# MoE phase: router-logit evacuation from PSUM, and ordering of the down-weight split and the first hidden-tile transposes

A Trainium2 kernel in raw Bass, reviewed for correctness before it was run.

## The reference

~~~python
import numpy as np
import jax
import jax.numpy as jnp
def _softmax(x, axis=-1):
    return jax.nn.softmax(x, axis=axis)
def _gelu(x):
    return jax.nn.gelu(x, approximate=True)
def _silu(x):
    return jax.nn.silu(x)
def _sigmoid(x):
    return jax.nn.sigmoid(x)
def _layernorm(x, axis=-1, eps=1e-05):
    m = jnp.mean(x, axis=axis, keepdims=True)
    v = jnp.var(x, axis=axis, keepdims=True)
    return (x - m) / jnp.sqrt(v + eps)
def _scatter_add(tgt, idx, src, axis=0):
    return tgt.at[idx].add(src)
def _segment_sum(src, seg, n):
    return jax.ops.segment_sum(src, seg, n)
kernel_name = 'mk_flamingo_gated_d2_seqx_r8_bb069c'
def setup_inputs(seed: int=0):
    np.random.seed(seed)
    _w = jnp.asarray
    def _rec_inputs():
        import jax
        import jax.numpy as jnp
        _rk = jax.random.key(seed)
        x = -0.0003929 + 0.9999 * jax.random.normal(jax.random.fold_in(_rk, 1), (16, 64, 512), jnp.float32)
        _lenS = 64 - jax.random.randint(jax.random.fold_in(_rk, 7), (16,), 0, max(1, 64 // 4) + 1, jnp.int32)
        _lenS2 = 64 - jax.random.randint(jax.random.fold_in(_rk, 8), (16,), 0, max(1, 64 // 4) + 1, jnp.int32)
        _ctx_4096P = jax.random.normal(jax.random.fold_in(_rk, 11), (16, 16, 512), jnp.float32)
        _ctx_4096c = jax.random.dirichlet(jax.random.fold_in(_rk, 511), 0.3 * jnp.ones((16,), jnp.float32), (16, 64))
        _ctx_4096t = jnp.einsum('bsk,bkd->bsd', _ctx_4096c, _ctx_4096P)
        _ctx_4096t = _ctx_4096t * jax.lax.rsqrt(jnp.mean(jnp.square(_ctx_4096t)) + 1e-12) * 0.953939
        ctx_4096 = 2.81802e-05 + 1.00001 * (_ctx_4096t + 0.3 * jax.random.normal(jax.random.fold_in(_rk, 611), (16, 64, 512), jnp.float32))
        pos_BxS2 = jnp.broadcast_to(jnp.arange(64, dtype=jnp.int32), (16, 64))
        _validS = jnp.arange(64)[None, :] < _lenS[:, None]
        _validS2 = jnp.arange(64)[None, :] < _lenS2[:, None]
        _causal = jnp.tril(jnp.ones((64, 64), dtype=bool))
        mask_BxSxS2_ik0 = jnp.where(jnp.broadcast_to(_validS2[:, None, :], (16, 64, 64)), 0, 1).astype(jnp.int32)
        mask_1x1xSxS2_ff0 = jnp.where(jnp.ones((1, 1, 64, 64), dtype=bool), 0.0, -1000000000.0).astype(jnp.float32)
        _g = jax.random.normal(jax.random.fold_in(_rk, 9001), (2, 2), jnp.float32)
        _g = jnp.sign(_g) * jnp.maximum(jnp.abs(_g), 1.0) + (_g == 0) * 1.0
        g_xattn = _g[0]
        g_ffn = _g[1]
        return (x, ctx_4096, pos_BxS2, mask_BxSxS2_ik0, mask_1x1xSxS2_ff0, g_xattn, g_ffn)
    x, ctx_4096, pos_BxS2, mask_BxSxS2_ik0, mask_1x1xSxS2_ff0, g_xattn, g_ffn = _rec_inputs()
    def _L0_xattn_setup():
        import jax, jax.numpy as jnp
        import numpy as np
        B, S, E = (2, 256, 512)
        H, KVH, D = (32, 8, 128)
        GROUPS = H // KVH
        MAX_POS = 512
        ROPE_THETA = 10000.0
        def _rope_tables(max_pos, dim, theta):
            inv_freq = 1.0 / theta ** (jnp.arange(0, dim, 2, dtype=jnp.float32) / dim)
            t = jnp.arange(max_pos, dtype=jnp.float32)
            freqs = jnp.einsum('i,j->ij', t, inv_freq)
            emb = jnp.concatenate([freqs, freqs], axis=-1)
            return (jnp.cos(emb), jnp.sin(emb))
        def _rotate_half(x):
            x1, x2 = (x[..., :x.shape[-1] // 2], x[..., x.shape[-1] // 2:])
            return jnp.concatenate([-x2, x1], axis=-1)
        key = jax.random.key(seed)
        ks = jax.random.split(key, 8)
        scale_w = 1.0 / np.sqrt(E)
        query = jax.random.normal(ks[0], (B, S, E), dtype=jnp.float32)
        k_in = jax.random.normal(ks[1], (B, S, E), dtype=jnp.float32)
        v_in = jax.random.normal(ks[2], (B, S, E), dtype=jnp.float32)
        position_ids = jnp.broadcast_to(jnp.arange(S, dtype=jnp.int64), (B, S))
        src_mask = jnp.tril(jnp.ones((S, S), dtype=jnp.int32))
        src_mask = jnp.broadcast_to(src_mask, (B, S, S))
        Wq = jax.random.normal(ks[3], (E, H * D), dtype=jnp.float32) * scale_w
        Wk = jax.random.normal(ks[4], (E, KVH * D), dtype=jnp.float32) * scale_w
        Wv = jax.random.normal(ks[5], (E, KVH * D), dtype=jnp.float32) * scale_w
        Wo = jax.random.normal(ks[6], (H * D, E), dtype=jnp.float32) * scale_w
        return {'query': query, 'key': k_in, 'value': v_in, 'position_ids': position_ids, 'src_mask': src_mask, 'Wq': Wq, 'Wk': Wk, 'Wv': Wv, 'Wo': Wo}
    _L0_xattn_all = _L0_xattn_setup()
    _L0_xattn_in = {k: v for k, v in _L0_xattn_all.items() if k in ('Wq', 'Wk', 'Wv', 'Wo')}
    del _L0_xattn_all
    def _L0_ffn_setup():
        import jax, jax.numpy as jnp
        import numpy as np
        NUM_EXPERTS = 16
        TOP_K = 2
        INTER = 56
        key = jax.random.key(seed)
        k1, k2, k3, k4, k5 = jax.random.split(key, 5)
        B, S, H = (4, 256, 512)
        scale = 0.02
        return {'hid': jax.random.normal(k1, (B, S, H), dtype=jnp.float32), 'gate_w': jax.random.normal(k2, (NUM_EXPERTS, H), dtype=jnp.float32) * scale, 'u': jax.random.normal(k3, (NUM_EXPERTS * INTER, H), dtype=jnp.float32) * scale, 'g': jax.random.normal(k4, (NUM_EXPERTS * INTER, H), dtype=jnp.float32) * scale, 'd': jax.random.normal(k5, (H, NUM_EXPERTS * INTER), dtype=jnp.float32) * scale}
    _L0_ffn_all = _L0_ffn_setup()
    _L0_ffn_in = {k: v for k, v in _L0_ffn_all.items() if k in ('gate_w', 'u', 'g', 'd')}
    del _L0_ffn_all
    def _L1_xattn_setup():
        import jax, jax.numpy as jnp
        import numpy as np
        B, Q, K, D = (1, 128, 6404, 512)
        H, KVH, HD = (32, 8, 128)
        GROUPS = H // KVH
        EPS = 1e-05
        def _rmsnorm(x, w):
            xf = x.astype(jnp.float32)
            var = jnp.mean(xf * xf, axis=-1, keepdims=True)
            return (xf * jax.lax.rsqrt(var + EPS)).astype(x.dtype) * w
        key = jax.random.key(seed)
        ks = jax.random.split(key, 8)
        s = 0.02
        return {'hidden_states': jax.random.normal(ks[0], (B, Q, D), jnp.float32), 'cross_attention_states': jax.random.normal(ks[1], (B, K, D), jnp.float32), 'attention_mask': jnp.zeros((B, 1, Q, K), jnp.float32), 'Wq': jax.random.normal(ks[2], (H * HD, D), jnp.float32) * s, 'Wk': jax.random.normal(ks[3], (KVH * HD, D), jnp.float32) * s, 'Wv': jax.random.normal(ks[4], (KVH * HD, D), jnp.float32) * s, 'Wo': jax.random.normal(ks[5], (D, H * HD), jnp.float32) * s, 'q_norm_w': jnp.ones((HD,), jnp.float32), 'k_norm_w': jnp.ones((HD,), jnp.float32)}
    _L1_xattn_all = _L1_xattn_setup()
    _L1_xattn_in = {k: v for k, v in _L1_xattn_all.items() if k in ('Wq', 'Wk', 'Wv', 'Wo', 'q_norm_w', 'k_norm_w')}
    del _L1_xattn_all
    def _L1_ffn_setup():
        import jax, jax.numpy as jnp
        import numpy as np
        LORA_R = 16
        SCALE = 16.0 / np.sqrt(16.0)
        NUM_EXPERTS = 4
        TOP_K = 2
        IN_F = 512
        OUT_F = 512
        key = jax.random.key(seed)
        k_x, k_a, k_b, k_r = jax.random.split(key, 4)
        x = jax.random.normal(k_x, (2, 256, IN_F), dtype=jnp.float32)
        A = jax.random.normal(k_a, (NUM_EXPERTS, LORA_R, IN_F), dtype=jnp.float32) * (1.0 / np.sqrt(IN_F))
        B = jax.random.normal(k_b, (NUM_EXPERTS, OUT_F, LORA_R), dtype=jnp.float32) * 0.02
        Wr = jax.random.normal(k_r, (NUM_EXPERTS, IN_F), dtype=jnp.float32) * 0.02
        return {'x': x, 'A': A, 'B': B, 'Wr': Wr}
    _L1_ffn_all = _L1_ffn_setup()
    _L1_ffn_in = {k: v for k, v in _L1_ffn_all.items() if k in ('A', 'B', 'Wr')}
    del _L1_ffn_all
    return {'x': x, 'ctx_4096': ctx_4096, 'pos_BxS2': pos_BxS2, 'mask_BxSxS2_ik0': mask_BxSxS2_ik0, 'mask_1x1xSxS2_ff0': mask_1x1xSxS2_ff0, 'g_xattn': g_xattn, 'g_ffn': g_ffn, 'L0_xattn_Wq': _L0_xattn_in['Wq'], 'L0_xattn_Wk': _L0_xattn_in['Wk'], 'L0_xattn_Wv': _L0_xattn_in['Wv'], 'L0_xattn_Wo': _L0_xattn_in['Wo'], 'L0_ffn_gate_w': _L0_ffn_in['gate_w'], 'L0_ffn_u': _L0_ffn_in['u'], 'L0_ffn_g': _L0_ffn_in['g'], 'L0_ffn_d': _L0_ffn_in['d'], 'L1_xattn_Wq': _L1_xattn_in['Wq'], 'L1_xattn_Wk': _L1_xattn_in['Wk'], 'L1_xattn_Wv': _L1_xattn_in['Wv'], 'L1_xattn_Wo': _L1_xattn_in['Wo'], 'L1_xattn_q_norm_w': _L1_xattn_in['q_norm_w'], 'L1_xattn_k_norm_w': _L1_xattn_in['k_norm_w'], 'L1_ffn_A': _L1_ffn_in['A'], 'L1_ffn_B': _L1_ffn_in['B'], 'L1_ffn_Wr': _L1_ffn_in['Wr']}
def reference(x, ctx_4096, pos_BxS2, mask_BxSxS2_ik0, mask_1x1xSxS2_ff0, g_xattn, g_ffn, L0_xattn_Wq, L0_xattn_Wk, L0_xattn_Wv, L0_xattn_Wo, L0_ffn_gate_w, L0_ffn_u, L0_ffn_g, L0_ffn_d, L1_xattn_Wq, L1_xattn_Wk, L1_xattn_Wv, L1_xattn_Wo, L1_xattn_q_norm_w, L1_xattn_k_norm_w, L1_ffn_A, L1_ffn_B, L1_ffn_Wr):
    import jax
    import jax.numpy as jnp
    def _L0_xattn_ref(query, key, value, position_ids, src_mask, Wq, Wk, Wv, Wo):
        import jax, jax.numpy as jnp
        import numpy as np
        B, S, E = (2, 256, 512)
        H, KVH, D = (32, 8, 128)
        GROUPS = H // KVH
        MAX_POS = 512
        ROPE_THETA = 10000.0
        def _rope_tables(max_pos, dim, theta):
            inv_freq = 1.0 / theta ** (jnp.arange(0, dim, 2, dtype=jnp.float32) / dim)
            t = jnp.arange(max_pos, dtype=jnp.float32)
            freqs = jnp.einsum('i,j->ij', t, inv_freq)
            emb = jnp.concatenate([freqs, freqs], axis=-1)
            return (jnp.cos(emb), jnp.sin(emb))
        def _rotate_half(x):
            x1, x2 = (x[..., :x.shape[-1] // 2], x[..., x.shape[-1] // 2:])
            return jnp.concatenate([-x2, x1], axis=-1)
        nb, q_len, _ = query.shape
        q = (query @ Wq).reshape(nb, q_len, H, D).transpose(0, 2, 1, 3)
        k = (key @ Wk).reshape(nb, q_len, KVH, D).transpose(0, 2, 1, 3)
        v = (value @ Wv).reshape(nb, q_len, KVH, D).transpose(0, 2, 1, 3)
        cos_t, sin_t = _rope_tables(MAX_POS, D, ROPE_THETA)
        cos = cos_t[position_ids][:, None]
        sin = sin_t[position_ids][:, None]
        q = q * cos + _rotate_half(q) * sin
        k = k * cos + _rotate_half(k) * sin
        k = jnp.repeat(k, GROUPS, axis=1)
        v = jnp.repeat(v, GROUPS, axis=1)
        scores = jnp.einsum('bhqd,bhkd->bhqk', q, k) / jnp.sqrt(jnp.float32(D))
        mask = src_mask[:, None]
        scores = jnp.where(mask == 0, jnp.float32(-1000000000.0), scores)
        attn = jax.nn.softmax(scores, axis=-1)
        x = jnp.einsum('bhqk,bhkd->bhqd', attn, v)
        x = x.transpose(0, 2, 1, 3).reshape(nb, q_len, H * D)
        return x @ Wo
    def _L0_ffn_ref(hid, gate_w, u, g, d):
        import jax, jax.numpy as jnp
        import numpy as np
        NUM_EXPERTS = 16
        TOP_K = 2
        INTER = 56
        B, S, H = hid.shape
        x = hid.reshape(-1, H)
        bs = x.shape[0]
        logits = x @ gate_w.T
        probs = jax.nn.softmax(logits.astype(jnp.float32), axis=-1)
        vals, idx = jax.lax.top_k(probs, TOP_K)
        vals = vals / jnp.sum(vals, axis=-1, keepdims=True)
        rows = jnp.arange(bs)[:, None]
        w = jnp.zeros((bs, NUM_EXPERTS), dtype=jnp.float32).at[rows, idx].set(vals)
        w = w.astype(x.dtype)
        gate_out = (x @ g.T).reshape(bs, NUM_EXPERTS, INTER)
        up_out = (x @ u.T).reshape(bs, NUM_EXPERTS, INTER)
        h = jax.nn.silu(gate_out) * up_out
        d_r = d.reshape(H, NUM_EXPERTS, INTER)
        out = jnp.einsum('bei,hei,be->bh', h, d_r, w)
        return out.reshape(B, S, H)
    def _L1_xattn_ref(hidden_states, cross_attention_states, attention_mask, Wq, Wk, Wv, Wo, q_norm_w, k_norm_w):
        import jax, jax.numpy as jnp
        import numpy as np
        B, Q, K, D = (1, 128, 6404, 512)
        H, KVH, HD = (32, 8, 128)
        GROUPS = H // KVH
        EPS = 1e-05
        def _rmsnorm(x, w):
            xf = x.astype(jnp.float32)
            var = jnp.mean(xf * xf, axis=-1, keepdims=True)
            return (xf * jax.lax.rsqrt(var + EPS)).astype(x.dtype) * w
        bsz, q_len, _ = hidden_states.shape
        kv_len = cross_attention_states.shape[1]
        q = (hidden_states @ Wq.T).reshape(bsz, q_len, H, HD).transpose(0, 2, 1, 3)
        k = (cross_attention_states @ Wk.T).reshape(bsz, kv_len, KVH, HD).transpose(0, 2, 1, 3)
        v = (cross_attention_states @ Wv.T).reshape(bsz, kv_len, KVH, HD).transpose(0, 2, 1, 3)
        q = _rmsnorm(q, q_norm_w)
        k = jnp.repeat(k, GROUPS, axis=1)
        v = jnp.repeat(v, GROUPS, axis=1)
        k = _rmsnorm(k, k_norm_w)
        scale = 1.0 / np.sqrt(HD)
        scores = jnp.einsum('bhqd,bhkd->bhqk', q, k) * scale
        scores = scores + attention_mask[:, :, :, :kv_len]
        probs = jax.nn.softmax(scores.astype(jnp.float32), axis=-1).astype(q.dtype)
        out = jnp.einsum('bhqk,bhkd->bhqd', probs, v)
        out = out.transpose(0, 2, 1, 3).reshape(bsz, q_len, H * HD)
        return out @ Wo.T
    def _L1_ffn_ref(x, A, B, Wr):
        import jax, jax.numpy as jnp
        import numpy as np
        LORA_R = 16
        SCALE = 16.0 / np.sqrt(16.0)
        NUM_EXPERTS = 4
        TOP_K = 2
        IN_F = 512
        OUT_F = 512
        orig_shape = x.shape
        flat = x.reshape(-1, orig_shape[-1])
        logits = flat @ Wr.T
        topk_vals, topk_idx = jax.lax.top_k(logits, TOP_K)
        T = flat.shape[0]
        neg_inf = jnp.finfo(logits.dtype).min
        sparse = jnp.full_like(logits, neg_inf)
        rows = jnp.arange(T)[:, None]
        sparse = sparse.at[rows, topk_idx].set(topk_vals)
        gates = jax.nn.softmax(sparse, axis=-1)
        mid = jnp.einsum('tf,erf->ter', flat, A)
        all_deltas = jnp.einsum('ter,eor->teo', mid, B) * SCALE
        delta = jnp.sum(gates[:, :, None] * all_deltas, axis=1)
        return delta.reshape(*orig_shape[:-1], -1)
    x = x + jnp.tanh(g_xattn[0]) * _L0_xattn_ref(_layernorm(x, axis=-1), ctx_4096, ctx_4096, pos_BxS2, mask_BxSxS2_ik0, L0_xattn_Wq, L0_xattn_Wk, L0_xattn_Wv, L0_xattn_Wo)
    x = x + jnp.tanh(g_ffn[0]) * _L0_ffn_ref(_layernorm(x, axis=-1), L0_ffn_gate_w, L0_ffn_u, L0_ffn_g, L0_ffn_d)
    x = x + jnp.tanh(g_xattn[1]) * _L1_xattn_ref(_layernorm(x, axis=-1), ctx_4096, mask_1x1xSxS2_ff0, L1_xattn_Wq, L1_xattn_Wk, L1_xattn_Wv, L1_xattn_Wo, L1_xattn_q_norm_w, L1_xattn_k_norm_w)
    x = x + jnp.tanh(g_ffn[1]) * _L1_ffn_ref(_layernorm(x, axis=-1), L1_ffn_A, L1_ffn_B, L1_ffn_Wr)
    return x
_drawn_inputs = setup_inputs
def setup_inputs(seed=0):
    import zlib
    import numpy as np
    out = dict(_drawn_inputs(seed))
    spreads = {'g_ffn': (-1.0, 0.6), 'L1_xattn_q_norm_w': (1.0, 0.6), 'L1_xattn_k_norm_w': (1.0, 0.6)}
    factors = {'L0_ffn_gate_w': 8.0, 'L0_ffn_u': 8.0, 'L0_ffn_g': 8.0, 'L0_ffn_d': 8.0}
    for name, (base, spread) in spreads.items():
        noise = np.random.default_rng([zlib.crc32(name.encode()), seed]).standard_normal(out[name].shape)
        drawn = base * np.exp(spread * noise) if base else spread * noise
        out[name] = jnp.asarray(drawn.astype(out[name].dtype))
    for name, factor in factors.items():
        out[name] = (out[name] * factor).astype(out[name].dtype)
    return out
~~~

## The kernel before

This version failed with a data race:

~~~text
PsumBankConflict: PSUM bank conflict (core 0): DVE READ(ps_q0) and the earlier Activation READ(ps_q0) both use PSUM bank 0, partitions 0-31, and nothing orders them: the earlier instruction is Activation instruction #318 and engine DVE is only synchronized with Activation instructions through #317. Two engines may not access one 2048-byte PSUM bank within the same 32-partition quadrant at the same time, reads included and whether or not their bytes overlap (here partitions 0-127 on Activation and 0-127 on DVE): the bank is one single-ported RAM per partition and the hardware does not arbitrate. On trn2 the NEFF runs to completion and NRT reports TRAINIUM_NC_ERROR_TYPE_PSUM_COLLISION (NRT_EXEC_COMPLETED_WITH_ERR, code 1004), a colliding read can return corrupted data and a colliding Activation or DVE write is mostly dropped; measured for every pairing of a PE write, an Activation read or write and a DVE read or write in one block, clean across quadrants and across banks. Order the two with a semaphore wait, or put them on different banks. (neuron-cc's scheduler fences such pairs, in a pass concourse does not run; Tile serializes the accesses to each PSUM bank.)
Prior Instruction I-1559 : ACT Activation wait:S[moe_g_done]>=1 out=[dt.float32@sg_set:[[896, 128], [1, 448]]] in=[dt.float32@ps_q0_set+16:[[512, 128], [1, 448]], dt.float32@zero_b_set:[[1, 128], [1, 1]], 1, 0] func=ActivationFunctionType.Silu  update:S[moe_silu]++1
[cut]
~~~

Parts that the change does not touch are left out, as marked.

~~~python
from contextlib import ExitStack
import concourse.bass as bass
import numpy as np
from concourse import mybir
P = 128
B, S, E = 16, 64, 512
T = B * S
NT = T // P
KC = E // P
H, G, D = 32, 8, 128
J = H // G
GB = 4
NB = G // GB
BW = GB * D
HALF = T // 2
PAIRS = NT // 2
JS = J * S
SC = PAIRS * JS
QB = 32
NQ = SC // QB
MAX_POS, THETA = 512, 10000.0
NX, INTER = 16, 56
FI = NX * INTER
FT = FI // P
FH = FI // 2
XH = NX // 2
RG = NX + FI
LX, LR, LO = 4, 16, 512
LM = LX * LR
LORA_SCALE = 16.0 / float(np.sqrt(16.0))
EPS = 1e-5
Q_SCALE = float(1.0 / np.sqrt(D))
MASKED = -1.0e30
BIG = 3.0e38
TAKEN, NO_MATCH = 3.3e38, 3.2e38
F32 = mybir.dt.float32
FR = mybir.dt.float32r
I32 = mybir.dt.int32
ALU = mybir.AluOpType
ACT = mybir.ActivationFunctionType
AX = mybir.AxisListType.X
# ... lines 42 to 46 left out
def build(nc, x, ctx_t, pos, mask0, mask1, gate_in, wq0, wq1, wk0, wk1, wv0, wv1, wo0, wo1, up_t, rglu_t, down_t,
# ... lines 48 to 50 left out
    class Stage:
        def __init__(self, name, again=None, earlier=None):
            self.name, self.made, self.earlier = name, again.made if again else {}, earlier or {}
        def __getitem__(self, what):
            if what not in self.made:
                self.made[what] = stack.enter_context(nc.semaphore(f"{self.name}_{what}"))
# ... lines 57 to 59 left out
    def alloc(where, *buffers):
        return [where.enter_context(nc.sbuf_tensor(n, shape, dt)) for n, shape, dt in buffers]
    with stack:
        ps_q = [stack.enter_context(nc.psum_tensor(f"ps_q{i}", [P, 512], F32)) for i in range(2)]
        ps_s = stack.enter_context(nc.psum_tensor("ps_s", [P, SC], F32))
        ps_b = [stack.enter_context(nc.psum_tensor(f"ps_b{i}", [P, 512], F32)) for i in range(4)]
# ... lines 66 to 81 left out
        kT_dram = nc.dram_tensor("kT_spill", [2, G, P, T], F32, kind="Internal").ap()
        v_hi_dram = nc.dram_tensor("v_hi_spill", [2, G, P, T], F32, kind="Internal").ap()
        v_lo_dram = nc.dram_tensor("v_lo_spill", [2, G, P, T], F32, kind="Internal").ap()
# ... lines 85 to 89 left out
        with ExitStack() as a:
            d_raw, = alloc(a, ("d_raw", [P, FT, E], F32))
        with ExitStack() as a:
            wo_last_lo, = alloc(a, ("wo_last_lo", [P, J, E], FR))
# ... lines 94 to 118 left out
        with ExitStack() as a:
            _, sg, gu, hid = alloc(
                a, ("pad_gated", [P, 4, KC, P], F32), ("sg", [P, 2, FH], F32), ("gu", [P, 2, FH], F32),
                ("hid", [P, FI], F32))
        with ExitStack() as a:
            a_raw, b_raw, a_mean, gate_l = alloc(
# ... lines 125 to 128 left out
        with ExitStack() as here:
# ... lines 130 to 140 left out
            with ExitStack() as a:
                q_t1, q_t2 = alloc(a, ("q_t1", [P, 2, HALF], F32), ("q_t2", [P, 2, HALF], F32))
            q_sq, _ = alloc(here, ("q_sq", [P, J, HALF], F32), ("pad_router", [P, 2 * KC * NX], F32))
            mx_a, mx_c, sm_a, sm_c, p_rec = alloc(
                here, ("mx_a", [P, NQ], F32), ("mx_c", [P, NQ], F32), ("sm_a", [P, NQ], F32),
                ("sm_c", [P, NQ], F32), ("p_rec", [P, NQ], F32))
        with ExitStack() as here:
            dT_hi, dT_lo, _, uT_hi, uT_lo, hdT_hi, hdT_lo = alloc(
                here, ("dT_hi", [P, FT, E], FR), ("dT_lo", [P, FT, E], FR), ("pad_up", [P, T], F32), ("uT_hi", [P, KC, FI], FR),
                ("uT_lo", [P, KC, FI], FR), ("hdT_hi", [P, FT, P], FR), ("hdT_lo", [P, FT, P], FR))
            (x_lg, x_th, x_at, x_rep, x_w, x_top, x_two, x_mid, half_less) = alloc(
                here, ("x_lg", [P, 2, NX], F32), ("x_th", [P, 2, NX], F32), ("x_at", [P, 2, NX], F32), ("x_rep", [P, 2, NX], F32),
                ("x_w", [P, 2, NX], F32), ("x_top", [P, 2, 8], F32), ("x_two", [P, 2, 8], F32), ("x_mid", [P, 2], F32), ("half_less", [P, 1], F32))
            alloc(here, ("pad_moe", [P, 576 + 704 - 10 * NX - 35], F32))
            gT_hi, gT_lo = alloc(here, ("gT_hi", [P, KC, RG], FR), ("gT_lo", [P, KC, RG], FR))
        offset0 = mask_i.bitcast(F32)
# ... lines 157 to 160 left out
        for per_unit, names in ((1, "scored s_turned s_masked mx_part s_max s_shifted p_exp sm_part sm_all p_rec "
                                    "p_normed p_turned p_hi p_lo"),
                                (J, "q_done q_rot o_done o_hi o_lo y_done y_added")):
            for name in names.split():
                att_signals[name] = per_unit * units
        ln_signals = {"sd": 2, "rs": 2} | dict.fromkeys(("stats", "moments", "normed", "transposed", "hi", "lo"), NT)
        att = [Stage("att")]
        att.append(Stage("att", att[0], att_signals))
        lns = [Stage("ln")]
        for n in range(1, 4):
            lns.append(Stage("ln", lns[0], {k: n * v for k, v in ln_signals.items()}))
        moe, lora = Stage("moe"), Stage("lora")
        xt = x.flatten_outer_dims().rearrange("(i p) e -> p i e", p=P)
        ot = out.flatten_outer_dims().rearrange("(i p) e -> p i e", p=P)
        WQ, WK, WV, WO = [wq0, wq1], [wk0, wk1], [wv0, wv1], [wo0, wo1]
# ... lines 176 to 190 left out
        HALVES = ((0, PAIRS), (PAIRS, NT))
# ... lines 192 to 212 left out
        def ln_turn(pe, c, i):
            pe.wait_ge(*c("normed", i + 1))
            if i >= 2:
                pe.wait_ge(*c("lo", i - 1))
            for k in range(KC):
                last = nc.tensor.transpose(ps_h[i % 2][:, k * P:(k + 1) * P], ln_buf[:, i % 2, k * P:(k + 1) * P], ident[:, :])
            last.then_inc(c["transposed"], 1)
        def ln_high(act, c, i):
            act.wait_ge(*c("transposed", i + 1))
            nc.scalar.activation(hT_hi[:, :, i * P:(i + 1) * P], ps_h[i % 2].rearrange("p (k t) -> p k t", k=KC),
                                 ACT.Copy).then_inc(c["hi"], 1)
        def ln_low(dve, c, i):
            dve.wait_ge(*c("hi", i + 1))
            nc.vector.tensor_tensor(hT_lo[:, :, i * P:(i + 1) * P], ps_h[i % 2].rearrange("p (k t) -> p k t", k=KC),
                                    hT_hi[:, :, i * P:(i + 1) * P].bitcast(F32), ALU.subtract).then_inc(c["lo"], 1)
        def ln_second(dve, c, beside):
            for i in range(PAIRS, PAIRS + 2):
# ... lines 230 to 235 left out
        BLOCKS = (("v", 0, 0), ("k", 0, 0), ("v", 1, 0), ("k", 1, 0), ("v", 0, 1), ("k", 0, 1), ("k", 1, 1), ("v", 1, 1))
        LATE = len(BLOCKS) - 1
        LATE_VALUES = 2 * NB - 1
        VALUE_BLOCKS = [n for n, (kind, lay, cb) in enumerate(BLOCKS) if kind == "v"]
        KEY_SPILLS = (0, GB, GB + 2, 2 * GB + 2, 2 * GB + 4)
        WARM = 20
        kv_banks = [ps_q[0], ps_q[1], ps_b[0], ps_b[1]]
        def prep_sync(sp):
            c = prep
# ... lines 245 to 289 left out
        def prep_act(act):
# ... lines 291 to 294 left out
            for m in range(2 * KC):
                k, half = m % KC, m // KC
                if half == 0:
                    act.wait_ge(kv[f"first{k}"], 16)
                    nc.scalar.activation(kw_hi[0][:, k, :], kw_raw[0][:, k, :], ACT.Copy).then_inc(kv["w_hi"], 1)
                act.wait_ge(c[f"ctx{m}"], 16)
                own = slice(half * HALF, (half + 1) * HALF)
                nc.scalar.activation(cT_hi[:, k, own], c_raw[:, k, own], ACT.Copy).then_inc(c["ctx_hi"], 1)
        def tables_pe(pe, h):
            c = prep
# ... lines 305 to 312 left out
        def tables_act(act, h):
            for kind in range(2):
                act.wait_ge(prep["tables_t"], 2 * h + kind + 1)
                nc.scalar.activation((cos_q, sin_q)[kind][:, h * HALF:(h + 1) * HALF], ps_b[2 + kind][:, :], ACT.Copy).then_inc(prep["tables"], 1)
        def kv_sync_load(sp, n):
            kind, lay, cb = BLOCKS[n]
            sp.dma_start(kw_raw[n % 2][:, :, :], (WV if kind == "v" else WK)[lay][cb]).then_inc(kv[f"raw{n % 2}"], 16)
        def kv_split_wait(eng, n):
            eng.wait_ge(kv["w_hi"], 4 * (n + 1))
            if n:
                eng.wait_ge(kv["w_lo"], 4 * n)
            else:
                eng.wait_ge(kv["w0_lo"], 4)
# ... lines 326 to 345 left out
        LATE_PARTS = ((0, 4), (4, 6), (6, NT - 1), (NT - 1, NT))
        LATE_SPILLS = 16 * 2 * NT
# ... lines 348 to 403 left out
        def kv_pe(pe):
# ... lines 405 to 408 left out
            for k in range(KC):
                parts = (("hi", "hi"), ("hi", "lo"), ("lo", "hi"))
                for ctx_part, w_part in parts:
                    if (ctx_part, w_part) == ("hi", "hi"):
                        pe.wait_ge(c["w_hi"], k + 1)
                        pe.wait_ge(prep["ctx_hi"], k + 1)
                    elif w_part == "lo":
                        pe.wait_ge(c["w0_lo"], k + 1)
                    else:
# ... lines 418 to 453 left out
        def kv_stage_keys(act, cb, i):
# ... lines 455 to 458 left out
            nc.scalar.activation(kT_st[:, :, i * P:(i + 1) * P], ps_b[2 + i % 2].rearrange("p (g t) -> p g t", g=GB),
                                 ACT.Copy).then_inc(c["k_staged1"], 1)
        def kv_values_hi(act, n, i):
            c = kv
            v = VALUE_BLOCKS.index(n)
            act.wait_ge(c["tile"], NT * n + i + 1)
            if i == 0 and v:
                act.wait_ge(c["v_spilled"], 16 * 2 * GB * v)
            nc.scalar.activation(vs_hi[:, i, :], kv_bank(n, i)[:, :], ACT.Copy).then_inc(c["v_hi"], 1)
        def kv_values_lo(dve, n, i):
            c = kv
# ... lines 470 to 473 left out
        def kv_act(act):
            c = kv
            def weights_hi(n):
# ... lines 477 to 480 left out
                for k in range(KC):
                    nc.scalar.activation(kw_hi[w][:, k, :], kw_raw[w][:, k, :], ACT.Copy).then_inc(c["w_hi"], 1)
            def key_norm(cb, n, i):
                act.wait_ge(c["tile"], NT * n + i + 1)
# ... lines 485 to 516 left out
        def kv_pool(pool):
            c = kv
            def weights_lo(n, k):
                w = n % 2
                pool.wait_ge(c["w_hi"], 4 * n + k + 1)
                nc.gpsimd.tensor_tensor(kw_lo[w][:, k, :], kw_raw[w][:, k, :], kw_hi[w][:, k, :].bitcast(F32),
                                        ALU.subtract).then_inc(c["w_lo"], 1)
            for n in range(LATE):
                kind, lay, cb = BLOCKS[n]
# ... lines 526 to 596 left out
        def att_wq_high(act, lay, g, j):
            c = att[lay]
            act.wait_ge(*c("wq_in", 16 * (g + 1)))
            if not (isinstance(g, int) and g == 0):
                act.wait_ge(*c("q_done", 8 * g - J + j + 1))
            nc.scalar.activation(wq_hi[:, :, j * D:(j + 1) * D], wq_raw[:, :, j * D:(j + 1) * D], ACT.Copy).then_inc(c["wq_hi"], 1)
        def att_wq_low(pool, lay, g, j):
            c = att[lay]
# ... lines 605 to 647 left out
        def att_sync(sp, lay):
# ... lines 649 to 661 left out
            else:
                sp.wait_ge(moe["u_done"], 2 * NT)
            load_k(0, 0)
            load_k(0, 1)
# ... lines 666 to 678 left out
            else:
                load_v(0)
                sp.wait_ge(moe["down"], NT)
                lora_load(sp)
            if lay:
# ... lines 684 to 706 left out
        LN_BESIDE = {0: (), 1: (0, 1), 2: (2, 3), 3: ()}
# ... lines 708 to 722 left out
        def query_bank(lay, h, j):
            return ps_q[(h + 1 + j) % 2 if lay else j % 2]
        def out_bank(u, t):
            late = isinstance(u, int) and u in (2 * G - 3, 2 * G - 2) and t == PAIRS - 1
            return ps_q[u % 2] if late else ps_b[t]
        def sums_bank(h):
            return ps_q[(h + 1) % 2]
        def att_pe(pe, lay, beside):
            c = att[lay]
# ... lines 732 to 759 left out
            def score(u, h, g):
# ... lines 761 to 764 left out
                elif lay:
                    pe.wait_ge(*lns[2]("lo", NT))
                for t in range(PAIRS):
                    for par in range(2):
# ... lines 769 to 797 left out
            def project_out(u, h, g, t):
# ... lines 799 to 804 left out
                for j in range(J):
                    hi, lo = wo_parts(lay, g, j)
                    last = three(out_bank(u, t)[:, :], o_hi[:, t, j, :], o_lo[:, t, j, :], hi, lo, j == 0, j == J - 1)
                last.then_inc(c["y_done"], 1)
            def step(g, h, do_project, do_score, do_finish, next_wq):
# ... lines 810 to 872 left out
            if lay == 0:
                pe.wait_ge(*lns[0]("lo", NT))
            else:
                pe.wait_ge(*lns[2]("lo", PAIRS))
            att_steps(pe, step)
            last = 2 * G - 1
# ... lines 879 to 908 left out
        def att_act(act, lay, beside):
            c = att[lay]
            def wo_high(g, j):
                act.wait_ge(*c("wo_in", 16 * (g + 1)))
                if not (isinstance(g, int) and g in (0, G - 1)):
                    act.wait_ge(*c("y_done", 8 * g))
                nc.scalar.activation(wo_parts(lay, g, j)[0], wo_raw[:, j, :], ACT.Copy).then_inc(c["wo_hi"], 1)
            def queries(u, h, j):
                act.wait_ge(*c("q_done", 4 * u + j + 1))
# ... lines 918 to 920 left out
                nc.scalar.activation(q_sq[:, j, :], bank[:, :], ACT.Square).then_inc(c["q_sq"], 1)
                nc.scalar.activation(qT[:, h, j, :], bank[:, :], ACT.Copy, scale=qk_w[:, 0:1]).then_inc(c["q_rot"], 1)
            def norms(u):
                act.wait_ge(*c("ssq_all", u + 1))
# ... lines 925 to 929 left out
            def last_sums(u):
                act.wait_ge(*c("ssq_t", u + 1))
                sums_of = r_t.rearrange("p (n q) -> p n q", q=QB)
                for k in range(4):
                    for qh in range(2):
                        src = 2 * (k // 2) + qh
                        last = nc.scalar.activation(r_s[k * QB:(k + 1) * QB, qh * NQ // 2:(qh + 1) * NQ // 2],
                                                    sums_of[src * QB:(src + 1) * QB, :, 0], ACT.Copy)
                last.then_inc(c["ssq_all"], 1)
            def exponentials(u):
# ... lines 940 to 942 left out
            def probs_high(u):
                act.wait_ge(*c("p_turned", u + 1))
                if not (isinstance(u, int) and u == 0):
                    act.wait_ge(*c("o_done", 4 * u))
                nc.scalar.activation(p_hi[:, :], pT[:, :], ACT.Copy).then_inc(c["p_hi"], 1)
            def out_high(u, n):
                half, par = divmod(n, 2)
# ... lines 950 to 952 left out
                nc.scalar.activation(o_hi[:, 2 * half:2 * half + 2, :, par * S:(par + 1) * S],
                                     ps_b[n].rearrange("p (t j q) -> p t j q", t=2, j=J), ACT.Copy).then_inc(c["o_hi"], 1)
            def step(g, h, do_project, do_score, do_finish, next_wq):
                uq, us, up = 2 * g + h, 2 * g + h - 1, 2 * g + h - 2
# ... lines 957 to 1046 left out
        def att_pool(pool, lay):
            c = att[lay]
            def wo_low(g, j):
                pool.wait_ge(*c("wo_hi", 4 * g + j + 1))
                hi, lo = wo_parts(lay, g, j)
                nc.gpsimd.tensor_tensor(lo, wo_raw[:, j, :], hi.bitcast(F32), ALU.subtract).then_inc(c["wo_lo"], 1)
            def rotate(u, h, j):
                pool.wait_ge(*c("q_read", 4 * u + j + 1))
# ... lines 1055 to 1133 left out
        def att_dve(dve, lay, beside):
            c = att[lay]
            def rotate(u, h, j):
# ... lines 1137 to 1143 left out
                half = D // 2
                nc.vector.tensor_tensor(q_t1[:, j % 2, :], ps_q[j % 2][:, :], cos_q[:, tok], ALU.mult).then_inc(c["q_cos"], 1)
                nc.vector.tensor_tensor(q_t2[0:half, j % 2, :], ps_q[j % 2][half:D, :], sin_q[half:D, tok], ALU.mult).then_inc(c["q_cos"], 1)
                nc.vector.tensor_tensor(q_t2[half:D, j % 2, :], ps_q[j % 2][0:half, :], sin_q[0:half, tok], ALU.mult).then_inc(c["q_read"], 1)
            def turn_scores(u, h):
                dve.wait_ge(*c("scored", u + 1))
# ... lines 1150 to 1302 left out
            if lay:
                dve.wait_ge(*c("qk_in", 16))
                nc.vector.tensor_tensor(qk_w[:, :], qk_in[:, 0:1], qk_in[:, 1:2], ALU.mult).then_inc(c["qk_w"], 1)
                ln_stat(dve, lns[2], NT - 1, lambda i: (moe["x_added"], i + 1))
                ln_rs(dve, lns[2], 1)
                ln_second(dve, lns[2], lambda i: None)
# ... lines 1309 to 1375 left out
            ln_norm(dve, ln, 0)
            ln_norm(dve, ln, 1)
            ln_stat(dve, ln, PAIRS, added)
            ln_norm(dve, ln, 2)
            ln_norm(dve, ln, 3)
            ln_low(dve, ln, 0)
            ln_low(dve, ln, 1)
            for t in (1, 2):
                add_output(last, 1, t)
                ln_stat(dve, ln, PAIRS + t, added)
            add_output(last, 1, 3)
            ln_low(dve, ln, 2)
            ln_low(dve, ln, 3)
            ln_stat(dve, ln, PAIRS + 3, added)
        def moe_load_g(sp):
            sp.dma_start(g_raw[:, :, :], rglu_t).then_inc(moe["g_in"], 16)
        def moe_sync(sp):
            c = moe
            sp.wait_ge(*att[0]("y_done", 4 * (2 * G - 2)))
            sp.dma_start(u_raw[:, :, :], up_t).then_inc(c["u_in"], 16)
            sp.wait_ge(*att[0]("y_done", 4 * 2 * G))
            sp.dma_start(d_raw[:, :, :], down_t).then_inc(c["d_in"], 16)
            sp.wait_ge(c["w_hi"], len(splits))
            sp.wait_ge(c["w_lo"], len(splits))
            att_load_wq(sp, 1, 0)
        def last_hidden(hT, n0, n1):
            return hT[:, n0 // 4, HALF + n0 % 4 * P:HALF + (n0 % 4 + n1 - n0) * P].rearrange("p (n t) -> p n t", t=P)
        splits = ([(w, n) for w in "gu" for n in range(4)] + [(w, n) for w in "gu" for n in range(4, FT)]
                  + [("d", n) for n in range(FT)])
        GU_SPLITS = {("g", 0): 4, ("u", 0): 8, ("g", 1): 11, ("u", 1): 14}
        SPLITS = {(0, -1): (0, 1, 2, 3), (1, -1): (4, 5, 6, 7), (1, 0): (8, 9), (1, 1): (10, 11), (1, 2): (12,), (1, 3): (13,)}
        def split_parts(m):
            w, n = splits[m]
            raw, hi, lo = {"g": (g_raw, gT_hi, gT_lo), "u": (u_raw, uT_hi, uT_lo), "d": (d_raw, dT_hi, dT_lo)}[w]
            if w == "d":
                return raw[:, n, :], hi[:, n, :], lo[:, n, :]
            own = slice(n * P, (n + 1) * P)
            if w == "g":
                own = slice(NX + n * P if n else 0, NX + (n + 1) * P)
            return raw[:, :, own], hi[:, :, own], lo[:, :, own]
        def split_high(act, m):
            w, n = splits[m]
            if n == 0:
                act.wait_ge(moe[f"{w}_in"], 16)
            if m == 0:
                act.wait_ge(*att[0]("scored", 2 * G))
            if (w, n) == ("u", 0):
                act.wait_ge(*att[0]("o_done", 4 * 2 * G))
            if (w, n) == ("d", 0):
                act.wait_ge(*att[0]("y_done", 4 * 2 * G))
            raw, hi, lo = split_parts(m)
            nc.scalar.activation(hi, raw, ACT.Copy).then_inc(moe["w_hi"], 1)
        def split_low(pool, m):
            pool.wait_ge(moe["w_hi"], m + 1)
            raw, hi, lo = split_parts(m)
            nc.gpsimd.tensor_tensor(lo, raw, hi.bitcast(F32), ALU.subtract).then_inc(moe["w_lo"], 1)
        def moe_beside_pe(h, t):
            pass
        def moe_beside_act(h, t):
            for m in SPLITS[h, t]:
                split_high(nc.scalar, m)
        def moe_beside_dve(h, t):
            pass
        def moe_pe(pe):
            c = moe
            def up(i, r, half, between=None):
                if i > 0:
                    pe.wait_ge(c["gu"], 2 * i + half - 1)
                if half == 0:
                    pe.wait_ge(*lns[1]("lo", i + 1))
                for bank, hi, lo, name in ((ps_q[half], gT_hi, gT_lo, "g_done"), (ps_b[half], uT_hi, uT_lo, "u_done")):
                    if i == 0:
                        pe.wait_ge(c["w_lo"], GU_SPLITS[name[0], half])
                        if name == "u_done":
                            pe.wait_ge(*att[0]("y_added", (2 * G - 1) * PAIRS + half + 1))
                    elif name == "g_done" and half == 0:
                        pe.wait_ge(c["x_lg"], i)
                    cols = slice(half * FH, (half + 1) * FH) if name == "u_done" else slice(half * (NX + FH), NX + (half + 1) * FH)
                    for k in range(KC):
                        tok = slice(i * P, (i + 1) * P)
                        last = three(bank[:, 0:cols.stop - cols.start], hT_hi[:, k, tok], hT_lo[:, k, tok], hi[:, k, cols], lo[:, k, cols], k == 0, k == KC - 1)
                    last.then_inc(c[name], 1)
                    if between and name == "g_done":
                        between()
            def hidden_parts(i, n):
                if isinstance(i, int) and i == NT - 1:
                    return last_hidden(hT_hi, n, n + 1)[:, 0, :], last_hidden(hT_lo, n, n + 1)[:, 0, :]
                return hdT_hi[:, n, :], hdT_lo[:, n, :]
            def hidden_t(i):
                pe.wait_ge(c["hid"], 2 * i + 2)
                if not (isinstance(i, int) and i == 0):
                    pe.wait_ge(c["hdT_lo"], 2 * i)
                for n in range(FT):
                    last = nc.tensor.transpose(ps_h[n // 4][:, (n % 4) * P:(n % 4 + 1) * P], hid[:, n * P:(n + 1) * P], ident[:, :])
                last.then_inc(c["hid_t"], 1)
            def down(i, r, between=None):
                pe.wait_ge(c["hdT_lo"], 2 * i + 2)
                if not (isinstance(i, int) and i < 2):
                    pe.wait_ge(c["x_added"], i - 1)
                for n in range(FT):
                    h_hi, h_lo = hidden_parts(i, n)
                    last = three(ps_b[2 + r][:, :], h_hi, h_lo, dT_hi[:, n, :], dT_lo[:, n, :], n == 0, n == FT - 1)
                    if between and n == FT // 2:
                        between()
                last.then_inc(c["down"], 1)
            def tile(i, r):
                up(i, r, 0)
                hidden_t(i - 1)
                up(i, r, 1)
                down(i - 1, 1 - r)
            def turns(i):
                ln_turn(pe, lns[1], i)
                ln_turn(pe, lns[1], i + 1)
            pe.wait_ge(*att[0]("y_added", (2 * G - 1) * PAIRS))
            up(0, 0, 0)
            turns(PAIRS)
            up(0, 0, 1)
            turns(PAIRS + 2)
            up(1, 1, 0)
            hidden_t(0)
            up(1, 1, 1)
            pe.wait_ge(*att[0]("y_added", 2 * G * PAIRS))
            pe.wait_ge(c["w_lo"], len(splits))
            down(0, 0)
            for i in range(2, NT - 1):
                tile(i, i % 2)
            up(NT - 1, 1, 0)
            hidden_t(NT - 2)
            def first_turns():
                pe.wait_ge(c["hdT_lo"], 2 * (NT - 1))
                ln_turn(pe, lns[2], 0)
                ln_turn(pe, lns[2], 1)
            def last_hidden_t():
                pe.wait_ge(*lns[2]("lo", PAIRS))
                hidden_t(NT - 1)
            up(NT - 1, 1, 1, first_turns)
            ln_turn(pe, lns[2], 2)
            ln_turn(pe, lns[2], 3)
            down(NT - 2, 0, last_hidden_t)
            down(NT - 1, 1)
        def moe_act(act):
            c = moe
            def tanh(i, r):
                act.wait_ge(c["x_mid"], i + 1)
                nc.scalar.activation(x_th[:, r, :], x_lg[:, r, :], ACT.Tanh, bias=x_mid[:, r:r + 1]).then_inc(c["x_th"], 1)
            def silu(i, half):
                act.wait_ge(c["g_done"], 2 * i + half + 1)
                if not (isinstance(i, int) and i == 0):
                    act.wait_ge(c["gu"], 2 * i + half - 1)
                own = slice(NX, NX + FH) if half == 0 else slice(0, FH)
                nc.scalar.activation(sg[:, half, :], ps_q[half][:, own], ACT.Silu, bias=zero_b[:, 0:1]).then_inc(c["silu"], 1)
            def hidden_hi(i):
                for b, (n0, n1) in enumerate(((0, 4), (4, FT))):
                    act.wait_ge(c["hid_t"], i + 1)
                    own_home = isinstance(i, int) and i == NT - 1
                    if not (isinstance(i, int) and i in (0, NT - 1)):
                        act.wait_ge(c["down"], i)
                    nc.scalar.activation(last_hidden(hT_hi, n0, n1) if own_home else hdT_hi[:, n0:n1, :], ps_h[b][:, 0:(n1 - n0) * P].rearrange("p (n t) -> p n t", t=P),
                                         ACT.Copy).then_inc(c["hdT_hi"], 1)
            def tile(i, r):
                silu(i, 0)
                tanh(i, r)
                hidden_hi(i - 1)
                silu(i, 1)
            ln_sd(act, lns[1], 1)
            act.wait_ge(c["w_lo"], GU_SPLITS["g", 1])
            silu(0, 0)
            tanh(0, 0)
            ln_high(act, lns[1], PAIRS)
            ln_high(act, lns[1], PAIRS + 1)
            silu(0, 1)
            for m in (14, 15):
                split_high(act, m)
            ln_high(act, lns[1], PAIRS + 2)
            ln_high(act, lns[1], PAIRS + 3)
            for m in range(16, len(splits)):
                split_high(act, m)
            for i in range(1, NT - 1):
                tile(i, i % 2)
            silu(NT - 1, 0)
            tanh(NT - 1, 1)
            ln_sd(act, lns[2], 0)
            hidden_hi(NT - 2)
            silu(NT - 1, 1)
            for i in range(PAIRS):
                ln_high(act, lns[2], i)
            hidden_hi(NT - 1)
            for j in range(J):
                att_wq_high(act, 1, 0, j)
            ln_sd(act, lns[2], 1)
        def moe_pool(pool):
            c = moe
            for m in range(2 * FT):
                split_low(pool, m)
            def weigh(i, r, half):
                if half == 0:
                    pool.wait_ge(c["x_w"], i + 1)
                pool.wait_ge(c["gu"], 2 * i + half + 1)
                if not (isinstance(i, int) and i == 0):
                    pool.wait_ge(c["hid_t"], i)
                w = x_w[:, r, half * XH:(half + 1) * XH]
                nc.gpsimd.tensor_tensor(hid[:, half * FH:(half + 1) * FH].rearrange("p (e n) -> p e n", e=XH),
                                        gu[:, half, :].rearrange("p (e n) -> p e n", e=XH), wide(w, INTER), ALU.mult).then_inc(c["hid"], 1)
            def tile(i, r):
                weigh(i, r, 0)
                weigh(i, r, 1)
            pool.wait_ge(c["w_lo"], GU_SPLITS["g", 1])
            for n in range(4):
                split_low(pool, 2 * FT + n)
            tile(0, 0)
            for n in range(4, FT):
                split_low(pool, 2 * FT + n)
            for i in range(1, NT):
                tile(i, i % 2)
            for j in range(J):
                att_wq_low(pool, 1, 0, j)
        def moe_dve(dve):
            c = moe
            def route(i, r):
                dve.wait_ge(c["g_done"], 2 * i + 1)
                if not (isinstance(i, int) and i < 2):
                    dve.wait_ge(c["hid"], 2 * i - 2)
                nc.vector.tensor_copy(x_lg[:, r, :], ps_q[0][:, 0:NX]).then_inc(c["x_lg"], 1)
                dve.wait_ge(c["x_lg"], i + 1)
                nc.vector.max(x_top[:, r, :], x_lg[:, r, :]).then_inc(c["x_top"], 1)
                dve.wait_ge(c["x_top"], i + 1)
                nc.vector.scalar_tensor_tensor(x_mid[:, r:r + 1], x_top[:, r, 0:1], x_top[:, r, 1:2], half_less[:, 0:1], ALU.add, ALU.mult).then_inc(c["x_mid"], 1)
                nc.vector.tensor_copy(x_two[:, r, 0:2], x_top[:, r, 0:2]).then_inc(c["x_two"], 1)
                dve.wait_ge(c["x_two"], i + 1)
                nc.vector.match_replace(x_rep[:, r, :], x_two[:, r, :], x_lg[:, r, :], TAKEN).then_inc(c["x_rep"], 1)
                dve.wait_ge(c["x_rep"], i + 1)
                nc.vector.tensor_scalar(x_at[:, r, :], x_rep[:, r, :], TAKEN, 0.5, ALU.is_ge, ALU.mult).then_inc(c["x_at"], 1)
                dve.wait_ge(c["x_at"], i + 1)
                dve.wait_ge(c["x_th"], i + 1)
                nc.vector.scalar_tensor_tensor(x_w[:, r, :], x_th[:, r, :], 1.0, x_at[:, r, :], ALU.add, ALU.mult).then_inc(c["x_w"], 1)
            def gated(i, half):
                dve.wait_ge(c["silu"], 2 * i + half + 1)
                dve.wait_ge(c["u_done"], 2 * i + half + 1)
                if not (isinstance(i, int) and i == 0):
                    dve.wait_ge(c["hid"], 2 * i + half - 1)
                nc.vector.tensor_tensor(gu[:, half, :], ps_b[half][:, 0:FH], sg[:, half, :], ALU.mult).then_inc(c["gu"], 1)
            def hidden_lo(i):
                for b, (n0, n1) in enumerate(((0, 4), (4, FT))):
                    dve.wait_ge(c["hdT_hi"], 2 * i + b + 1)
                    hi, lo = hdT_hi[:, n0:n1, :], hdT_lo[:, n0:n1, :]
                    if isinstance(i, int) and i == NT - 1:
                        hi, lo = last_hidden(hT_hi, n0, n1), last_hidden(hT_lo, n0, n1)
                    nc.vector.tensor_tensor(lo, ps_h[b][:, 0:(n1 - n0) * P].rearrange("p (n t) -> p n t", t=P),
                                            hi.bitcast(F32), ALU.subtract).then_inc(c["hdT_lo"], 1)
            def add_output(i, r):
                dve.wait_ge(c["down"], i + 1)
                xi = x_sb[:, bass.ds(i, 1), :].rearrange("p o e -> p (o e)")
                nc.vector.scalar_tensor_tensor(xi, ps_b[2 + r][:, :], gates[:, 2:3], xi, ALU.mult, ALU.add).then_inc(c["x_added"], 1)
            def tile(i, r):
                route(i, r)
                gated(i, 0)
                hidden_lo(i - 1)
                gated(i, 1)
                add_output(i - 1, 1 - r)
            ln_rs(dve, lns[1], 1)
            ln_norm(dve, lns[1], PAIRS)
            ln_norm(dve, lns[1], PAIRS + 1)
            nc.vector.memset(x_two[:, :, :], NO_MATCH).then_inc(c["x_clear"], 1)
            nc.vector.memset(half_less[:, :], -0.5).then_inc(c["x_clear"], 1)
            dve.wait_ge(c["x_clear"], 2)
            route(0, 0)
            gated(0, 0)
            ln_low(dve, lns[1], PAIRS)
            ln_norm(dve, lns[1], PAIRS + 2)
            ln_low(dve, lns[1], PAIRS + 1)
            ln_norm(dve, lns[1], PAIRS + 3)
            gated(0, 1)
            ln_low(dve, lns[1], PAIRS + 2)
            ln_low(dve, lns[1], PAIRS + 3)
            for i in range(1, NT - 1):
                tile(i, i % 2)
# ... lines 1652 to 1681 left out
        LN = LM + LX
        ROUTE_STEPS = 10 + 5
        mid_banks = [ps_q[1], ps_q[0]]
        def delta_bank(i):
            return (ps_b + [ps_h[0], mid_banks[1], ps_b[0], ps_h[1]])[i]
# ... lines 1687 to 1690 left out
        def lora_mean_pe(pe):
            pe.wait_ge(lora["a_in"], 16)
            pe.wait_ge(moe["gu"], 2 * NT)
            for k in range(KC):
                last = nc.tensor.matmul(ps_b[0][:, 0:P], ones[:, :], a_raw[:, k, :], start=k == 0, stop=k == KC - 1)
            last.then_inc(lora["a_sum"], 1)
        def lora_mean_act(act):
            act.wait_ge(lora["a_sum"], 1)
            nc.scalar.activation(a_mean[:, :], ps_b[0][:, 0:P], ACT.Copy, scale=-1.0 / E).then_inc(lora["a_mean"], 1)
        def lora_center(pool):
            pool.wait_ge(lora["a_mean"], 1)
# ... lines 1702 to 1720 left out
        LORA_BESIDE = {0: ("turn 1",), 1: ("turn 2", "turn 3", "mid 0", "mid 1"), 2: ("turn 4", "mid 2", "mid 3", "turn 5"),
# ... lines 1722 to 1726 left out
        def lora_x_act(act, i):
            act.wait_ge(lora["x_t"], i + 1)
            nc.scalar.activation(xT[:, :, i * P:(i + 1) * P], ps_h[i % 2].rearrange("p (k t) -> p k t", k=KC), ACT.Copy).then_inc(lora["x_T"], 1)
        def lora_beside_act(h, t):
            if (h, t) == (0, -1):
                nc.scalar.activation(gate_l[:, :], gates[:, 3:4], ACT.Copy, scale=LORA_SCALE).then_inc(lora["gate_l"], 1)
                nc.scalar.wait_ge(lora["b_in"], 32)
                nc.scalar.wait_ge(lora["gate_l"], 1)
                nc.scalar.activation(b_raw[:, :], b_raw[:, :], ACT.Copy, scale=gate_l[:, 0:1]).then_inc(lora["b_s"], 1)
        def lora_stats(dve, added):
            for i in range(PAIRS, NT - 1):
# ... lines 1738 to 1778 left out
        def lora_act(act):
# ... lines 1780 to 1784 left out
            def gated_copy(h):
                act.wait_ge(c["gated_t"], h + 1)
                nc.scalar.activation(mT[:, 2 * h:2 * h + 2, :], mid_banks[0][:, 2 * h * P:(2 * h + 2) * P].rearrange("p (i t) -> p i t", t=P),
                                     ACT.Copy).then_inc(c["m_T"], 1)
            lora_x_act(act, 1)
            ln_rs_act(act, lns[3], 0)
# ... lines 1791 to 1798 left out
            act.wait_ge(c["delta"], 1)
            nc.scalar.activation(first_delta(), delta_bank(0).rearrange("p (k t) -> p k t", k=KC), ACT.Copy).then_inc(c["first_out"], 1)
            gated_copy(1)
            act.wait_ge(c["delta"], NT)
            nc.scalar.activation(x_sb[:, NT - 1, :], delta_bank(NT - 1)[:, :], ACT.Copy).then_inc(c["x_last"], 1)
        def lora_dve(dve):
            c = lora
# ... lines 1806 to 1908 left out
def kernel(**inputs):
# ... lines 1910 to 1913 left out
    for name, a in laid_out({k: np.asarray(v) for k, v in inputs.items()}).items():
        a = np.ascontiguousarray(a)
        arrays[f"in_{name}"] = a
        args.append(nc.dram_tensor(f"in_{name}", a.shape, mybir.dt.from_np(a.dtype), kind="ExternalInput").ap())
    args.append(nc.dram_tensor("out", (B, S, E), F32, kind="ExternalOutput").ap())
# ... lines 1919 to 1922 left out
~~~

## The change

The router logits and the first gate half share one PSUM bank, `ps_q[0]`. The change moves the logit copy from the Vector engine to the Scalar engine, which already reads that bank for Silu, so a single engine evacuates it. The routing chain on the Vector engine then starts from `x_lg` in SBUF, and its wait on `hid` moves below the max. Two further waits are added: the down-weight split waits until all gate and up low parts exist, and the first hidden transpose waits until the layer norm's last low parts have left `ps_h`.

~~~diff
--- before.py
+++ after.py
@@ -1422,8 +1422,9 @@
             if (w, n) == ("u", 0):
                 act.wait_ge(*att[0]("o_done", 4 * 2 * G))
             if (w, n) == ("d", 0):
                 act.wait_ge(*att[0]("y_done", 4 * 2 * G))
+                act.wait_ge(moe["w_lo"], 2 * FT)
             raw, hi, lo = split_parts(m)
             nc.scalar.activation(hi, raw, ACT.Copy).then_inc(moe["w_hi"], 1)
         def split_low(pool, m):
             pool.wait_ge(moe["w_hi"], m + 1)
@@ -1462,9 +1463,11 @@
                     return last_hidden(hT_hi, n, n + 1)[:, 0, :], last_hidden(hT_lo, n, n + 1)[:, 0, :]
                 return hdT_hi[:, n, :], hdT_lo[:, n, :]
             def hidden_t(i):
                 pe.wait_ge(c["hid"], 2 * i + 2)
-                if not (isinstance(i, int) and i == 0):
+                if i == 0:
+                    pe.wait_ge(*lns[1]("lo", NT))
+                else:
                     pe.wait_ge(c["hdT_lo"], 2 * i)
                 for n in range(FT):
                     last = nc.tensor.transpose(ps_h[n // 4][:, (n % 4) * P:(n % 4 + 1) * P], hid[:, n * P:(n + 1) * P], ident[:, :])
                 last.then_inc(c["hid_t"], 1)
@@ -1514,8 +1517,13 @@
             down(NT - 2, 0, last_hidden_t)
             down(NT - 1, 1)
         def moe_act(act):
             c = moe
+            def logits(i, r):
+                act.wait_ge(c["g_done"], 2 * i + 1)
+                if i >= 2:
+                    act.wait_ge(c["x_rep"], i - 1)
+                nc.scalar.activation(x_lg[:, r, :], ps_q[0][:, 0:NX], ACT.Copy).then_inc(c["x_lg"], 1)
             def tanh(i, r):
                 act.wait_ge(c["x_mid"], i + 1)
                 nc.scalar.activation(x_th[:, r, :], x_lg[:, r, :], ACT.Tanh, bias=x_mid[:, r:r + 1]).then_inc(c["x_th"], 1)
             def silu(i, half):
@@ -1532,13 +1540,15 @@
                         act.wait_ge(c["down"], i)
                     nc.scalar.activation(last_hidden(hT_hi, n0, n1) if own_home else hdT_hi[:, n0:n1, :], ps_h[b][:, 0:(n1 - n0) * P].rearrange("p (n t) -> p n t", t=P),
                                          ACT.Copy).then_inc(c["hdT_hi"], 1)
             def tile(i, r):
+                logits(i, r)
                 silu(i, 0)
                 tanh(i, r)
                 hidden_hi(i - 1)
                 silu(i, 1)
             ln_sd(act, lns[1], 1)
+            logits(0, 0)
             act.wait_ge(c["w_lo"], GU_SPLITS["g", 1])
             silu(0, 0)
             tanh(0, 0)
             ln_high(act, lns[1], PAIRS)
@@ -1551,8 +1561,9 @@
             for m in range(16, len(splits)):
                 split_high(act, m)
             for i in range(1, NT - 1):
                 tile(i, i % 2)
+            logits(NT - 1, 1)
             silu(NT - 1, 0)
             tanh(NT - 1, 1)
             ln_sd(act, lns[2], 0)
             hidden_hi(NT - 2)
@@ -1591,14 +1602,12 @@
                 att_wq_low(pool, 1, 0, j)
         def moe_dve(dve):
             c = moe
             def route(i, r):
-                dve.wait_ge(c["g_done"], 2 * i + 1)
-                if not (isinstance(i, int) and i < 2):
-                    dve.wait_ge(c["hid"], 2 * i - 2)
-                nc.vector.tensor_copy(x_lg[:, r, :], ps_q[0][:, 0:NX]).then_inc(c["x_lg"], 1)
                 dve.wait_ge(c["x_lg"], i + 1)
                 nc.vector.max(x_top[:, r, :], x_lg[:, r, :]).then_inc(c["x_top"], 1)
+                if i >= 2:
+                    dve.wait_ge(c["hid"], 2 * i - 2)
                 dve.wait_ge(c["x_top"], i + 1)
                 nc.vector.scalar_tensor_tensor(x_mid[:, r:r + 1], x_top[:, r, 0:1], x_top[:, r, 1:2], half_less[:, 0:1], ALU.add, ALU.mult).then_inc(c["x_mid"], 1)
                 nc.vector.tensor_copy(x_two[:, r, 0:2], x_top[:, r, 0:2]).then_inc(c["x_two"], 1)
                 dve.wait_ge(c["x_two"], i + 1)
~~~

## The check

The check is the build for the chip, then a run in the instruction-level simulator with its race detector on. The run must end, and the outputs must be finite and agree with the reference within bounds. The ways it can end:

A. it passes
B. a data race: two accesses to the same memory (SBUF, PSUM or DRAM) that nothing orders, a PSUM bank conflict among them
C. a semaphore race: a wait that different increments can meet, or an increment or clear that is not ordered with a wait and can change what the wait sees
D. deadlock or hang: instructions wait on each other for ever, whether the build finds the cycle, the simulator stops, or the run times out
E. NaN or inf turns up in an output or on the way
F. wrong values: finite, but they differ from the reference by more than the check allows
G. a read of memory that was never written or still holds another tile's data, or an access out of bounds
H. the build refuses the kernel: no space, an operand or instruction that the hardware rules do not allow, or a check of the builder such as low-precision accumulation
I. the chip stops the program with an error

## The review, before the run

**`ps_q[0]`, the reported conflict.** PE writes it in `up(i, r, 0)`. Its readers are now `logits` and `silu(i, 0)`, both on ACT, and `route` no longer touches PSUM. Before tile i is written, PE waits `gu >= 2*i-1` (so `silu(i-1, 0)` is done) and `x_lg >= i` (so `logits(i-1)` is done). `ps_q[1]` has only `silu(i, 1)` as reader, and PE waits `gu >= 2*i`. At the start, `y_added` at 60 covers the late attention output that used `ps_q[0]`. Safe.

**`x_lg`.** The writer is now ACT alone.
- Max and match_replace follow `dve.wait_ge(c["x_lg"], i + 1)`.
- `tanh` on ACT reads it after `x_mid >= i+1`, which descends from `x_lg >= i+1` through DVE. The same-engine read-after-write is therefore ordered.
- Reuse of slot r: `x_rep >= i-1` is exactly match_replace(i-2), and max(i-2) is earlier in the same queue.
- `tanh(i-2)` is covered as well. `g_done >= 2*i+1` needs `gu >= 2*i-1`, and `gated(i-1, 0)` follows `route(i-1)`, which waited `x_th >= i`.
- First write over possibly aliased attention memory: `g_done >= 1` comes after all attention work on PE, and the softmax and query scratch is upstream of that.

**Moved `hid` wait.** It protects `x_w[:, r]` from `weigh(i-2)`: 2(i-2)+2 = 2i-2, and it still precedes the write of `x_w`. Only max into `x_top` now runs before it. The old readers of `x_top` are on DVE, which already waited for `x_two >= i-1`. `x_mid` against `tanh(i-2)` is closed by the `x_th` wait in `route(i-2)`.

**`ps_h`.** `hid >= 2` says nothing about `ln_low` of tiles 6 and 7, which DVE issues after `gated(0, 1)`. The new `lns[1]("lo", NT)` closes that, and ACT's `ln_high` reads with it. Later tiles wait `hdT_lo >= 2*i`, meaning both banks have been read. `hidden_lo` waits `2*i + b + 1`, so DVE reads bank b only after ACT has left it.

**Down split.** FT = 7, so `2 * FT` = 14 is every g and u low part. ACT previously knew only 11 when it reached split 14, so u parts 4–6 could still be in use on POOL. The new wait closes that, assuming `dT_hi` overlays the raw up weights.

**Deadlock, prologue.**
- ACT: `logits(0)`, `silu(0,0)`, `tanh(0)`, `ln_high` 4 and 5, `silu(0,1)`, splits 14 and 15, `ln_high` 6 and 7, remaining splits.
- PE: `up(0,0)`, turns 4 and 5, `up(0,1)`, turns 6 and 7, `up(1,0)`, `hidden_t(0)`.
- High splits 0–13 are issued beside attention, so POOL reaches `w_lo` = 14 without later ACT work.
- `lo` = NT needs turns 6 and 7, which precede `hidden_t(0)` on PE.
- POOL's splits 14–17 need `w_hi` 18, which ACT issues before `tile(1)`; nothing there waits for `hid`.
- In steady state `logits` waits on the same `g_done` as `silu`, plus an `x_rep` two tiles old. No cycle found.

**Counts.** `logits` runs once at 0, six times in the loop and once at NT-1: 8 `x_lg` increments from one engine. `w_lo`, `x_rep` and `lo` each have one incrementing engine too.

**Other buffers.** `sg` (`gu >= 2i+half-1`), `gu` (`hid >= 2i+half-1`), `hid` (`hid_t >= i`), `hdT` (`down >= i`) and `ps_b[2+r]` (`x_added >= i-1`) all match their previous users.

**Numerics.** An fp32 ACT Copy feeds both max and match_replace from the same SBUF values, so the equality match is unaffected. With the negated midpoint, 0.5·(1+tanh) gives the two-way softmax.

**Least trust.** The hidden DVE tail after the tile loop, and the SBUF overlays of the MoE buffers. The earlier run stopped at the first Silu, so it says nothing about what follows. The order of `hidden_lo(NT-2)` against `gated(NT-1, 1)` cannot be read here, though the change does not alter it.

Chances: A 71%, B 13%, C 3%, D 5%, E 1%, F 4%, G 1%, H 1%, I 1%.

Forecast: A.

## The result

The version passed the check. It also gave the right result on a Trainium2 chip.

## Why

The decisive place is `ps_q[0]`. The earlier run failed because ACT and DVE both read that bank and nothing ordered them. The ACT instruction in the message waits `S[moe_g_done]>=1`, which is `silu(0, 0)`, since its wait is `2 * i + half + 1`. The old `route(0, 0)` waited for the same count on DVE before its `tensor_copy` of `ps_q[0][:, 0:NX]`. Disjoint columns did not help, because the conflict is per bank and quadrant.

After the change the logit copy is `nc.scalar.activation(x_lg[:, r, :], ps_q[0][:, 0:NX], ACT.Copy)`. It sits in the same ACT queue as the Silu, and `route` now takes the logits from `x_lg` in SBUF and reads no PSUM. This removes the pair of readers instead of fencing it.

PE must still not overwrite the bank early. `up(i, r, 0)` waits for `c["gu"]` at `2 * i - 1`, which is `gated(i - 1, 0)` and so follows `silu(i - 1, 0)`. It also waits for `c["x_lg"]` at `i`, the logit copy of tile i-1. That semaphore changed its incrementing engine but kept its count: one before the loop, six in it, one after, eight in all. A second increment left behind on DVE could have let both this wait and the routing wait pass early (not run).

`x_lg` has two slots. The copy for tile i reuses the slot of tile i-2, whose last DVE reader is `match_replace`. `act.wait_ge(c["x_rep"], i - 1)` names it exactly. The visible code also implies it: `g_done` at `2 * i + 1` follows `gu` at `2 * i - 1`, and `gated(i - 1, 0)` stands after `route(i - 1)` on DVE. The same path covers `tanh(i - 2)`, through the wait on `x_th`.

The wait on `hid` moved but still stands before the write of `x_w`. Two `weigh` calls per tile make `2 * i - 2` the end of tile i-2, so the slot is free. The visible code implies this order as well: `gated(i - 1, 1)`, earlier in the same DVE queue, waits for `hid` at the same count, `2 * i - 2`.

For `ps_h`, the old `hidden_t(0)` waited only for `hid` at 2. On DVE, `gated(0, 1)` is followed by `ln_low` of tiles 6 and 7, which read both `ps_h` banks, while `hid` waits on the gated product and the routing weights, not on those reads. The new `pe.wait_ge(*lns[1]("lo", NT))` puts the transposes after those reads. It cannot block PE for ever: `turns(PAIRS + 2)`, which feeds them, stands before `hidden_t(0)` in PE order.

For the down split, ACT had waited for `w_lo` at 11 before `silu(0, 0)`, and splits 14 and 15 come later with nothing in between that implies 14. Splits 11 to 13 are `u` parts 4 to 6. `act.wait_ge(moe["w_lo"], 2 * FT)` raises the count to 14. It is reachable, because `SPLITS` issues exactly 14 high parts beside attention and POOL does those low parts first.

Two things stay open. No run removes the `ps_h` wait or the down-split wait alone, so it is not shown that each was needed. The allocation of `u_raw` and `g_raw` is left out, so which bytes `dT_hi` would overwrite is not settled here.

## On a chip

A simulator pass does not show how the engines' accesses fall in time on a chip, and the Trainium skill's page "PSUM — Partial Sum Buffer" reports that colliding reads can return wrong data near the edge of an overlap even without an error. Here the version also gave the right result on a Trainium2 chip, which agrees with the ordering read from the code but does not by itself prove every order.

## The review in hindsight

The forecast of a pass was right. The step that decided it was checking that `route` "no longer touches PSUM" and that PE's two waits, `gu` and `x_lg`, still cover both ACT readers of `ps_q[0]`. The step on `ps_h` was as useful: it saw that `hid >= 2` says nothing about `ln_low` of tiles 6 and 7, and then confirmed from PE's order that the added wait is reachable.

The down-split step named its assumption about the overlay openly, which is as far as the visible code allows.

The review's count for `x_rep >= i-1` is right. It could have added that the chain it uses in the next sentence for `tanh(i-2)` also covers `match_replace`, so that wait adds no order the visible code lacked. The moved `hid` wait is redundant in the same way, because `gated(i-1, 1)` has already waited for `2 * i - 2` on DVE.

## What to carry to other kernels

When two engines read one PSUM bank after the same producer, disjoint columns do not make it safe; order the reads, or give both to one engine. When a copy moves to another engine, recount its semaphore over every trip and check each slot's old readers from the new engine's side. A first reported race says nothing about later ones, so check the other hand-overs of shared banks in the same phase too.
